# A change to a kernel

A Trainium2 kernel in raw Bass. Each change is traced through the code before it is run; then its result is given, and at the end why.

## The inputs

From the reference program:

~~~python
kernel_name = 'mk_adaln_d1_jaxref_r8_610ca8'
~~~

The reference program's inputs, by name, type and shape:

~~~text
L0_attn_hidden_states: float32 [1, 1024, 512]
L0_attn_scales_q: float32 [4, 4096]
L0_attn_scales_k: float32 [4, 1024]
L0_attn_scales_v: float32 [4, 1024]
L0_attn_scales_o: float32 [32, 512]
L0_attn_qw_q: int32 [512, 4096]
L0_attn_qw_k: int32 [512, 1024]
L0_attn_qw_v: int32 [512, 1024]
L0_attn_qw_o: int32 [4096, 512]
L0_ffn_W_gate: float16 [1792, 512]
L0_ffn_W_up: float16 [1792, 512]
L0_ffn_W_down: float16 [512, 1792]
L0_c: float32 [1, 512]
L0_wmod: float32 [512, 3072]
~~~

## The kernel

This version passes the check below. Parts that the changes do not touch are left out, as marked.

~~~python
from contextlib import ExitStack
from concourse import mybir
ALU = mybir.AluOpType
ACT = mybir.ActivationFunctionType
AX = mybir.AxisListType
F32 = mybir.dt.float32
F32R = mybir.dt.float32r
BF16 = mybir.dt.bfloat16
F16 = mybir.dt.float16
I32 = mybir.dt.int32
P = 128
S, H = 1024, 512
NH, NKV, HD = 32, 8, 128
HPG = NH // NKV
M = 1792
KT = H // P
ST = S // P
QB = 512
NB = S // QB
TPB = QB // P
# ... lines 21 to 23 left out
JWK, JWV, JWQ, JWO = 0, 1, 2, 2 + HPG
SCALE = float(HD) ** -0.5
EPS = 1e-5
# ... lines 27 to 29 left out
def f32(ap):
    return ap.bitcast(F32)
class Allocator:
    def __init__(self, nc, ctx):
        self.nc, self.ctx = nc, ctx
    def sbuf(self, name, shape, dt=F32):
        return self.ctx.enter_context(self.nc.sbuf_tensor(name, shape, dt))
# ... lines 37 to 40 left out
    def psum(self, name, shape, dt=F32):
        return self.ctx.enter_context(self.nc.psum_tensor(name, shape, dt))
    def sem(self, name):
        return self.ctx.enter_context(self.nc.semaphore(name))
class Normalise:
    def __init__(self, al, tag, x, xn, z, shift, scale1, ident, hT_hi, hT_lo):
        self.x, self.xn, self.z, self.shift, self.scale1 = x, xn, z, shift, scale1
        self.ident, self.hT_hi, self.hT_lo = ident, hT_hi, hT_lo
# ... lines 49 to 52 left out
    def use(self, banks, columns=None):
        self.banks = banks
        if columns is not None:
            self.stats, self.mv, self.var, self.std, self.rstd, self.fix = columns
    def tokens_dve(self, dve, b):
        x, mv, var, std, rstd, fix = self.x, self.mv, self.var, self.std, self.rstd, self.fix
        tiles, half = range(b * TPB, (b + 1) * TPB), slice(b * TPB, (b + 1) * TPB)
        for i in tiles:
            dve.bn_stats(self.stats[:, i, :], x[:, i, :]).then_inc(self.stats_done, 1)
        for i in tiles:
            dve.wait_ge(self.stats_done, i + 1)
            dve.bn_aggr(mv[:, i, :], self.stats[:, i, :]).then_inc(self.aggr_done, 1)
        dve.wait_ge(self.aggr_done, (b + 1) * TPB)
        dve.tensor_scalar(var[:, half], mv[:, half, 1], EPS, None, ALU.add).then_inc(self.var_done, 1)
        step = 5 * b
        dve.wait_ge(self.std_done, b + 1)
        dve.reciprocal(rstd[:, half], std[:, half]).then_inc(self.rstd_done, 1)
        dve.wait_ge(self.rstd_done, step + 1)
        dve.tensor_tensor(fix[:, half], rstd[:, half], rstd[:, half], ALU.mult).then_inc(self.rstd_done, 1)
        dve.wait_ge(self.rstd_done, step + 2)
        dve.tensor_tensor(fix[:, half], fix[:, half], var[:, half], ALU.mult).then_inc(self.rstd_done, 1)
        dve.wait_ge(self.rstd_done, step + 3)
        dve.tensor_scalar(fix[:, half], fix[:, half], -0.5, 1.5, ALU.mult, ALU.add).then_inc(self.rstd_done, 1)
        dve.wait_ge(self.rstd_done, step + 4)
        dve.tensor_tensor(rstd[:, half], rstd[:, half], fix[:, half], ALU.mult).then_inc(self.rstd_done, 1)
        dve.wait_ge(self.rstd_done, step + 5)
        for i in tiles:
            dve.tensor_scalar(self.xn[:, i, :], x[:, i, :], mv[:, i, 0:1], rstd[:, i:i + 1],
                              ALU.subtract, ALU.mult).then_inc(self.xn_done, 1)
    def root_act(self, act, b):
        half = slice(b * TPB, (b + 1) * TPB)
        act.wait_ge(self.var_done, b + 1)
        act.activation(self.std[:, half], self.var[:, half], ACT.Sqrt).then_inc(self.std_done, 1)
    def piece_pe(self, pe, n):
        b, kt = n // KT, n % KT
        if kt == 0:
            pe.wait_ge(self.xn_done, (b + 1) * TPB)
        banks = len(self.banks)
        if n >= banks:
            pe.wait_ge(self.modulated, n - banks + 1)
        for t in range(TPB):
            mm = pe.transpose(self.banks[n % banks][:, t * P:(t + 1) * P],
                              self.xn[:, b * TPB + t, kt * P:(kt + 1) * P], self.ident[:, :])
        mm.then_inc(self.turned, 1)
    def piece_act(self, act, n):
        b, kt = n // KT, n % KT
        act.wait_ge(self.turned, n + 1)
        if n >= 2:
            act.wait_ge(self.lo_done, n - 1)
        act.activation(self.z[:, n % 2, :], self.banks[n % len(self.banks)], ACT.Identity,
                       bias=self.shift[:, kt:kt + 1], scale=self.scale1[:, kt:kt + 1]).then_inc(self.modulated, 1)
        act.wait_ge(self.modulated, n + 1)
        act.copy(self.hT_hi[:, kt, b * QB:(b + 1) * QB], self.z[:, n % 2, :]).then_inc(self.hi_done, 1)
    def piece_lo(self, eng, n):
        b, kt = n // KT, n % KT
        c = slice(b * QB, (b + 1) * QB)
        eng.wait_ge(self.hi_done, n + 1)
        eng.tensor_tensor(self.hT_lo[:, kt, c], self.z[:, n % 2, :], f32(self.hT_hi[:, kt, c]),
                          ALU.subtract).then_inc(self.lo_done, 1)
def chunks_of(n):
    b, t = n // (HPG * TPB), n % TPB
    first = n if b == 0 else HPG * TPB + 2 * (n - HPG * TPB)
    width = b * TPB + t + 1
    return [(first + k, TPB * k, min(TPB, width - TPB * k)) for k in range(b + 1)]
# ... lines 117 to 125 left out
def attention_phase(nc, hT_hi, hT_lo, acc, ident, masks, kT_hi, kT_lo, pT_hi, pT_lo, x, z2, norm2, gates, mod_cols, raw,
# ... lines 127 to 130 left out
    with ctx:
        al = Allocator(nc, ctx)
        sbuf, psum, sem = al.sbuf, al.psum, al.sem
        cosT, sinT = sbuf("cosT", [P, S]), sbuf("sinT", [P, S])
        v_hi, v_lo = sbuf("v_hi", [P, ST, HD], F32R), sbuf("v_lo", [P, ST, HD], F32R)
        kv_parts = [al.sbuf_shared(n, [P, KT, HD], [P, H]) for n in ("wk_hi", "wk_lo", "wv_hi", "wv_lo")]
        q_parts = [[al.sbuf_shared(f"wq_{n}{h}", [P, KT, HD], [P, H]) for n in ("hi", "lo")] for h in range(HPG)]
        (wk_hi, wk_lo, wv_hi, wv_lo), kv_places = [x[0] for x in kv_parts], [x[1] for x in kv_parts]
        wq_hi, wq_lo = [x[0][0] for x in q_parts], [x[1][0] for x in q_parts]
# ... lines 140 to 144 left out
        qT_hi, qT_lo = sbuf("qT_hi", [P, 2, QB], F32R), sbuf("qT_lo", [P, 2, QB], F32R)
        swapped, roped = sbuf("swapped", [P, QB]), sbuf("roped", [P, QB])
        cosed, sined = gates[:, 0, :], gates[:, 1, :]
        probs = sbuf("probs", [P, 2, S])
        vT = probs[:, 0, :]
        roped_k = sbuf("roped_k", [P, NB, QB])
        (ctx_hi, w_shift), (ctx_lo, w_scale1) = (al.sbuf_shared(n, [P, HPG, QB]) for n in ("ctx_hi", "ctx_lo"))
        ctx_full = sbuf("ctx_full", [P, QB])
        r_spread = z2
        neg_max = sbuf("neg_max", [P, 2])
        mod_sign, mod_mag = sbuf("mod_sign", [P, 2 * KT]), sbuf("mod_mag", [P, 2 * KT])
        row_sum = sbuf("row_sum", [P, 2, TPB])
        row_recip = sbuf("row_recip", [P, 2, TPB])
        ps = psum("ps", [P, 8, 512])
# ... lines 159 to 182 stand in the diff
        gate_ready, gate_copied = sem("gate_ready"), sem("gate_copied")
        residual_scaled = [sem("residual_scaled_pool"), sem("residual_scaled_dve")]
        residual_added = [sem(f"residual_added{b}") for b in range(NB)]
        tables_loaded = sem("tables_loaded")
        w_loaded = [sem("w_loaded0"), sem("w_loaded1")]
        w_dequant, w_hi_done, w_lo_done = sem("w_dequant"), sem("w_hi_done"), sem("w_lo_done")
        k_proj, k_swapped, k_cos, k_sin, k_roped, k_hi_done, k_lo_done = (
            sem(n) for n in ("k_proj", "k_swapped", "k_cos", "k_sin", "k_roped", "k_hi_done", "k_lo_done"))
        v_proj, v_copied, v_turned, v_hi_done, v_lo_done = (
            sem(n) for n in ("v_proj", "v_copied", "v_turned", "v_hi_done", "v_lo_done"))
        q_proj, q_swapped, q_cos, q_sin, q_roped, q_hi_done, q_lo_done = (
            sem(n) for n in ("q_proj", "q_swapped", "q_cos", "q_sin", "q_roped", "q_hi_done", "q_lo_done"))
        scores_ready, min_ready, probs_ready = sem("scores_ready"), sem("min_ready"), sem("probs_ready")
        turn_ready, turn_hi, turn_lo = sem("turn_ready"), sem("turn_hi"), sem("turn_lo")
        recip_ready, r_turned, r_copied = sem("recip_ready"), sem("r_turned"), sem("r_copied")
        ctx_ready, ctx_scaled, ctx_hi_done, ctx_lo_done = (
            sem(n) for n in ("ctx_ready", "ctx_scaled", "ctx_hi_done", "ctx_lo_done"))
        out_ready, out_added = sem("out_ready"), sem("out_added")
# ... lines 201 to 209 left out
        def jobs_in(g, u, last):
            before = sum(len(x) for x in JOBS_IN[:u])
            jobs = []
            for i, k in enumerate(JOBS_IN[u]):
# ... lines 214 to 220 left out
        def out_tile(g, u, t, first):
            if u == 0:
                return None if first else (1, t, g * ST - TPB + t, CTX)
            if (u - OUT_AT, t) in OUT_SLOTS:
                i = OUT_SLOTS.index((u - OUT_AT, t))
                return 0, i, g * ST + i, PROJ
# ... lines 227 to 237 left out
        def w_parts(k):
            if k == JWK:
                hi, lo = wk_hi, wk_lo
            elif k == JWV:
                hi, lo = wv_hi, wv_lo
            elif k < JWO:
                hi, lo = wq_hi[k - JWQ], wq_lo[k - JWQ]
            else:
                return wo_hi[k - JWO][:, :], wo_lo[k - JWO][:, :]
            return hi[:, :, :].rearrange("p t n -> p (t n)"), lo[:, :, :].rearrange("p t n -> p (t n)")
# ... lines 248 to 253 left out
        def wait_bank(eng, g, kind, number):
            at = USES.index((kind, number))
            if at < 2 and g == 0:
                return
            before, k = USES[at - 2]
            gb = g if at >= 2 else g - 1
            if before == "T":
                eng.wait_ge(turn_lo, gb * CHUNKS + k + 1)
            else:
                eng.wait_ge(r_copied, gb * UNITS + k + 1)
        def chunk(bank, nj):
            return TURN[bank][:, 0:nj * P].rearrange("p (j q) -> p j q", q=P)
# ... lines 266 to 271 stand in the diff
            eng.wait_ge(scaled, count)
            eng.tensor_tensor(acc[:, i, :], acc[:, i, :], x[:, i, :], ALU.add).then_inc(done, 1)
        @block.sync
        def _(sp):
            def load_job(g, k, slot):
                sp.dma_start(w_int[:, slot, :], wjobs[g, k]).then_inc(w_loaded[slot], 16)
                sp.dma_start(w_scale[:, slot, :], sjobs[g, k].partition_broadcast(P)).then_inc(w_loaded[slot], 16)
            def load_x(b, loaded):
                sp.dma_start(x[:, b * TPB:(b + 1) * TPB, :],
                             x_dram[b * QB:(b + 1) * QB, :].rearrange("(t p) n -> p t n", p=P)).then_inc(loaded[b], 16)
            def load_mod2(j):
                col, places, _ = MOD2[j]
                for kt in range(KT):
                    sp.dma_start(places[kt][:, :], wmod_dram[kt * P:(kt + 1) * P, col * H:(col + 1) * H])\
# ... lines 286 to 294 stand in the diff
            load_x(1, x_loaded)
            for k in range(1, AHEAD):
                if k >= 2:
                    sp.wait_ge(w_dequant, k - 1)
                load_job(0, k, k % 2)
                if k == 1:
                    sp.dma_start(cosT[:, :], cos_dram).then_inc(tables_loaded, 16)
                    sp.dma_start(sinT[:, :], sin_dram).then_inc(tables_loaded, 16)
            for g, k, number, slot in all_jobs(0, False)[:2]:
                sp.wait_ge(w_dequant, number - 1)
                load_job(g, k, slot)
            def body(g, first, last):
# ... lines 307 to 309 left out
                for u in range(UNITS):
# ... lines 311 to 314 left out
                    if last and u in MOD2_LOAD:
                        j = MOD2_LOAD.index(u)
                        if j == 0:
                            sp.wait_ge(v_proj, NKV * NB)
                        elif j == 1:
                            sp.wait_ge(mod2_sums, KT)
                        else:
                            sp.wait_ge(q_proj, g * UNITS + HPG + 2 * (j - 1))
                        load_mod2(j)
                if last:
                    sp.wait_ge(ctx_ready, NKV * UNITS)
                    for b in range(NB):
# ... lines 327 to 332 left out
        def _(pool):
            pool.memset(ones[:, :], 1.0).then_inc(ones_ready, 1)
            def w_lo(number, k, slot):
                hi, lo = w_parts(k)
                pool.wait_ge(w_hi_done, number + 1)
                pool.tensor_tensor(lo, w_full[:, slot, :], f32(hi), ALU.subtract).then_inc(w_lo_done, 1)
            def q_add(unit):
                pool.wait_ge(q_sin, unit + 1)
                pool.tensor_tensor(roped[:, :], cosed, sined, ALU.add).then_inc(q_roped, 1)
            def ctx_lo_part(g, u):
# ... lines 343 to 361 stand in the diff
                    if not (last and u == UNITS - 1):
                        pool.wait_ge(q_lo_done, g * UNITS + u + 1)
                        q_add(g * UNITS + u + 1)
                    for w in range(UNITS):
                        if ctx_split_slot(w)[0] == u:
                            ctx_lo_part(g, w)
                    for _, k, number, slot in jobs_in(g, u, last):
                        w_lo(number, k, slot)
                ctx_lo_part(g, UNITS - 2)
                if last:
# ... lines 372 to 381 left out
                    pool.wait_ge(norm2.lo_done, 2)
                    for n in range(2, KT):
                        norm2.piece_lo(pool, n)
            over_groups(body)
        @block.scalar
        def _(act):
            def w_hi(number, k, slot):
                act.wait_ge(w_dequant, number + 1)
                act.copy(w_parts(k)[0], w_full[:, slot, :]).then_inc(w_hi_done, 1)
            def swap_halves(src):
                act.copy(swapped[0:64, :], src[64:128, :])
                return act.copy(swapped[64:128, :], src[0:64, :])
            def q_swap(unit, src):
                act.wait_ge(q_proj, unit + 1)
                swap_halves(src).then_inc(q_swapped, 1)
            def q_hi(unit, u):
                act.wait_ge(q_roped, unit + 1)
                act.copy(qT_hi[:, u % 2, :], roped[:, :]).then_inc(q_hi_done, 1)
            def turn(g, n):
                for c, j0, nj in chunks_of(n):
                    act.wait_ge(turn_ready, g * CHUNKS + c + 1)
                    act.copy(turned_parts(n, j0, nj)[0], chunk(bank_of("T", c), nj)).then_inc(turn_hi, 1)
            def r_copy(g, u):
# ... lines 405 to 407 left out
                act.copy(r_spread[:, u % 2, :], TURN[bank_of("R", u)]).then_inc(r_copied, 1)
            def ctx_hi_part(g, u):
# ... lines 410 to 412 left out
                act.copy(ctx_hi[:, u % HPG, :], ctx_full[:, :]).then_inc(ctx_hi_done, 1)
            def k_swap(g, half):
                act.wait_ge(k_proj, g * NB + half + 1)
                if half:
                    act.wait_ge(k_sin, g * NB + half)
                swap_halves(KEYS[half]).then_inc(k_swapped, 1)
            def k_hi(g, half):
                act.wait_ge(k_roped, g * NB + half + 1)
                act.copy(kT_hi[:, half * QB:(half + 1) * QB], roped_k[:, half, :]).then_inc(k_hi_done, 1)
            def v_copy(g, half):
                act.wait_ge(v_proj, g * NB + half + 1)
                act.copy(vT[:, half * QB:(half + 1) * QB], VALUES[half]).then_inc(v_copied, 1)
            def v_hi_part(g):
                act.wait_ge(v_turned, g + 1)
# ... lines 427 to 457 stand in the diff
                    width = (u // HPG * TPB + t + 1) * P
                    more = not (last and u == UNITS - 1)
                    if t == 0 and more:
                        q_swap(g * UNITS + u + 1, PROJ)
                    if n >= 2:
                        turn(g, n - 2)
                    if u and t == 2:
                        r_copy(g, u - 1)
                    act.wait_ge(min_ready, g * TILES + n + 1)
                    act.activation(probs[:, n % 2, 0:width], SCORES[n % 2][:, 0:width], ACT.Exp,
                                   bias=neg_max[:, n % 2:n % 2 + 1], scale=-1.0,
                                   accum_out=row_sum[:, u % 2, t:t + 1]).then_inc(probs_ready, 1)
                    if t == 1 and more:
                        q_hi(g * UNITS + u + 1, u + 1)
# ... lines 472 to 475 left out
                    if 2 <= t < 2 + len(jobs):
                        _, k, number, slot = jobs[t - 2]
                        w_hi(number, k, slot)
                ctx_hi_part(g, UNITS - 2)
                if not last:
                    k_swap(g + 1, 0)
                    k_swap(g + 1, 1)
                turn(g, TILES - 2)
                if not last:
                    k_hi(g + 1, 0)
                    v_copy(g + 1, 0)
                turn(g, TILES - 1)
                r_copy(g, UNITS - 1)
                if not last:
                    k_hi(g + 1, 1)
                    v_copy(g + 1, 1)
# ... lines 492 to 494 left out
                else:
                    for j in range(2):
                        act.wait_ge(gate_ready, j + 1)
                        act.copy(gates[:, j, :], GATE_ROWS[j]).then_inc(gate_copied, 1)
                    norm2.root_act(act, 0)
                    for n in range(KT):
                        norm2.piece_act(act, n)
# ... lines 502 to 504 left out
        def _(dve):
            def dequant(g, k, number, slot, count):
                dve.wait_ge(w_loaded[slot], count * 32)
                if not (isinstance(number, int) and number < 2):
                    dve.wait_ge(w_lo_done, number - 1)
                dve.scalar_tensor_tensor(out=w_full[:, slot, :], in0=w_int[:, slot, :], scalar=-ZERO,
                                         in1=w_scale[:, slot, :], op0=ALU.add, op1=ALU.mult).then_inc(w_dequant, 1)
            def q_rope(unit, u, src, first=False):
                c = slice(u // HPG * QB, (u // HPG + 1) * QB)
                dve.wait_ge(q_swapped, unit + 1)
                if not first:
                    dve.wait_ge(q_roped, unit)
                dve.scalar_tensor_tensor(out=cosed, in0=src, scalar=-SCALE, in1=cosT[:, c],
                                         op0=ALU.mult, op1=ALU.mult).then_inc(q_cos, 1)
                dve.scalar_tensor_tensor(out=sined, in0=swapped[:, :], scalar=-SCALE, in1=sinT[:, c],
                                         op0=ALU.mult, op1=ALU.mult).then_inc(q_sin, 1)
            def q_lo_part(unit, u):
                dve.wait_ge(q_hi_done, unit + 1)
                dve.tensor_tensor(qT_lo[:, u % 2, :], roped[:, :], f32(qT_hi[:, u % 2, :]),
                                  ALU.subtract).then_inc(q_lo_done, 1)
            def k_rope(g, half):
# ... lines 526 to 528 left out
                dve.tensor_tensor(roped_k[:, half, :], KEYS[half], cosT[:, c], ALU.mult).then_inc(k_cos, 1)
                if not isinstance(g, int) or g:
                    dve.wait_ge(q_roped, g * UNITS + 1)
                dve.tensor_tensor(sined, swapped[:, :], sinT[:, c], ALU.mult).then_inc(k_sin, 1)
                dve.wait_ge(k_cos, i)
                dve.wait_ge(k_sin, i)
                dve.tensor_tensor(roped_k[:, half, :], roped_k[:, half, :], sined, ALU.add).then_inc(k_roped, 1)
                dve.wait_ge(k_roped, i)
            def k_lo_part(g, half):
                c = slice(half * QB, (half + 1) * QB)
                dve.wait_ge(k_hi_done, g * NB + half + 1)
                dve.tensor_tensor(kT_lo[:, c], roped_k[:, half, :], f32(kT_hi[:, c]),
                                  ALU.subtract).then_inc(k_lo_done, 1)
            def v_lo_part(g):
                dve.wait_ge(v_hi_done, g + 1)
                dve.tensor_tensor(v_lo[:, :, :].rearrange("p t d -> p (t d)"), VTURN,
                                  f32(v_hi[:, :, :].rearrange("p t d -> p (t d)")), ALU.subtract).then_inc(v_lo_done, 1)
            def turn(g, n):
                for c, j0, nj in chunks_of(n):
                    hi, lo = turned_parts(n, j0, nj)
                    dve.wait_ge(turn_hi, g * CHUNKS + c + 1)
                    dve.tensor_tensor(lo, chunk(bank_of("T", c), nj), f32(hi), ALU.subtract).then_inc(turn_lo, 1)
            def recip(g, u):
# ... lines 552 to 554 left out
                dve.reciprocal(row_recip[:, u % 2, :], row_sum[:, u % 2, :]).then_inc(recip_ready, 1)
            def ctx_scale(g, u):
# ... lines 557 to 559 left out
                dve.tensor_tensor(ctx_full[:, :], CTX, r_spread[:, u % 2, :], ALU.mult).then_inc(ctx_scaled, 1)
            def out_add(number, tile, src):
                dve.wait_ge(out_ready, number + 1)
                dve.tensor_tensor(acc[:, tile, :], src, acc[:, tile, :], ALU.add).then_inc(out_added, 1)
            def weigh(rows, kt, total, sums, count):
                if kt == 0:
                    dve.tensor_scalar(total, rows, c_silu[:, kt:kt + 1], None, ALU.mult).then_inc(sums, 1)
                else:
                    dve.wait_ge(sums, count)
                    dve.scalar_tensor_tensor(out=total, in0=rows, scalar=c_silu[:, kt:kt + 1], in1=total,
                                             op0=ALU.mult, op1=ALU.add).then_inc(sums, 1)
            def mod2_sum(j, kt):
                _, places, total = MOD2[j]
                dve.wait_ge(mod2_loaded[j], 16 * KT)
                weigh(places[kt][:, :], kt, total, mod2_sums, j * KT + kt)
            def mod2_columns():
                gates, rest = slice(0, 2 * KT), slice(2 * KT, 3 * KT)
                dve.wait_ge(mod2_ready, 1)
                dve.tensor_scalar(mod_sign[:, :], PROJ[:, gates], 0.0, 2.0, ALU.is_ge, ALU.mult).then_inc(mod2_steps, 1)
                dve.tensor_scalar(mod_mag[:, :], PROJ[:, gates], -1.0, None, ALU.mult).then_inc(mod2_steps, 1)
                dve.tensor_copy(mod_cols[:, rest], PROJ[:, rest]).then_inc(mod2_steps, 1)
                dve.tensor_scalar(mod_cols[:, 3 * KT:4 * KT], PROJ[:, 3 * KT:4 * KT], 1.0, None,
                                  ALU.add).then_inc(mod2_steps, 1)
                dve.wait_ge(mod2_steps, 4)
                dve.tensor_tensor(mod_mag[:, :], mod_mag[:, :], PROJ[:, gates], ALU.max).then_inc(mod2_steps, 1)
                dve.wait_ge(mod2_steps, 5)
                dve.tensor_scalar(mod_mag[:, :], mod_mag[:, :], 0.25, None, ALU.max).then_inc(mod2_steps, 1)
# ... lines 587 to 623 stand in the diff
                    u, t = n // TPB, n % TPB
                    width = (u // HPG * TPB + t + 1) * P
                    more = not (last and u == UNITS - 1)
                    if t == 0 and u:
                        recip(g, u - 1)
                    dve.wait_ge(scores_ready, g * TILES + n + 1)
                    dve.tensor_reduce(neg_max[:, n % 2:n % 2 + 1], SCORES[n % 2][:, 0:width], AX.X,
                                      ALU.min).then_inc(min_ready, 1)
                    if pending is not None:
                        b, i, number, bank = pending
                        if first and number == 0:
                            dve.wait_ge(out_added, 1)
                        out_add(number, b * TPB + i, bank)
                    pending = out_tile(g, u, t, first)
                    if t == 0 and more:
                        q_rope(g * UNITS + u + 1, (u + 1) % UNITS, PROJ)
                    if t == 2 and more:
                        q_lo_part(g * UNITS + u + 1, u + 1)
                    jobs = jobs_in(g, u, last)
                    if 1 <= t < 1 + len(jobs):
                        gj, k, number, slot = jobs[t - 1]
                        before = sum(len(x) for x in JOBS_IN[:u]) + t - 1
                        dequant(gj, k, number, slot, AHEAD // 2 + g * (JOBS // 2) + before // 2 + 1)
# ... lines 647 to 666 left out
                dve.tensor_tensor(ctx_lo[:, HPG - 1, :], ctx_full[:, :], f32(ctx_hi[:, HPG - 1, :]),
                                  ALU.subtract).then_inc(ctx_lo_done, 1)
# ... lines 669 to 691 left out
        def _(pe):
            def projected(out, w_hi, w_lo, b, tiles=range(KT)):
                c = slice(b * QB, (b + 1) * QB)
                for kt in tiles:
                    pe.matmul(out, w_hi[:, kt, :], hT_hi[:, kt, c], start=(kt == 0), stop=False)
                    pe.matmul(out, w_hi[:, kt, :], hT_lo[:, kt, c], start=False, stop=False)
                    mm = pe.matmul(out, w_lo[:, kt, :], hT_hi[:, kt, c], start=False, stop=(kt == KT - 1))
                return mm
            def scores(g, n):
# ... lines 701 to 705 left out
                if n == 0:
                    pe.wait_ge(k_lo_done, (g + 1) * NB)
# ... lines 708 to 717 left out
            def turn(g, n):
                pe.wait_ge(probs_ready, g * TILES + n + 1)
                for c, j0, nj in chunks_of(n):
# ... lines 721 to 724 left out
                    for j in range(nj):
                        mm = pe.transpose(TURN[bank_of("T", c)][:, j * P:(j + 1) * P],
                                          probs[:, n % 2, (j0 + j) * P:(j0 + j + 1) * P], ident[:, :])
                    mm.then_inc(turn_ready, 1)
            def turn_recips(g, u):
                pe.wait_ge(recip_ready, g * UNITS + u + 1)
                wait_bank(pe, g, "R", u)
                for t in range(TPB):
                    mm = pe.transpose(TURN[bank_of("R", u)][:, t * P:(t + 1) * P],
                                      row_recip[:, u % 2, t:t + 1].to_broadcast([P, P]), ident[:, :])
                mm.then_inc(r_turned, 1)
            def times_v(g, u, side):
# ... lines 737 to 743 left out
                c = slice(side * 2 * P, (side + 1) * 2 * P)
                tiles = b * TPB + 2 * side + 2
                for j in range(tiles):
                    at = j + TPB * (1 - b)
                    pe.matmul(CTX[:, c], v_hi[:, j, :], pT_hi[:, at, c], start=(j == 0), stop=False)
                    pe.matmul(CTX[:, c], v_hi[:, j, :], pT_lo[:, at, c], start=False, stop=False)
                    mm = pe.matmul(CTX[:, c], v_lo[:, j, :], pT_hi[:, at, c], start=False, stop=(j == tiles - 1))
                if side == 1:
                    mm.then_inc(ctx_ready, 1)
            def project_out(tt, out):
                q = slice(tt * P, (tt + 1) * P)
                for h in range(HPG):
                    pe.matmul(out, ctx_hi[:, h, q], wo_hi[h][:, :], start=(h == 0), stop=False)
                    pe.matmul(out, ctx_hi[:, h, q], wo_lo[h][:, :], start=False, stop=False)
                    mm = pe.matmul(out, ctx_lo[:, h, q], wo_hi[h][:, :], start=False, stop=(h == HPG - 1))
                mm.then_inc(out_ready, 1)
            def keys(g):
                for half in range(NB):
                    projected(KEYS[half], wk_hi, wk_lo, half).then_inc(k_proj, 1)
            def values(g, half):
                if half == 0 and not (isinstance(g, int) and g == 0):
                    pe.wait_ge(probs_ready, g * TILES)
                projected(VALUES[half], wv_hi, wv_lo, half).then_inc(v_proj, 1)
            def turn_values(g):
                pe.wait_ge(v_copied, (g + 1) * NB)
                for j in range(ST):
                    mm = pe.transpose(VTURN[:, j * P:(j + 1) * P], vT[:, j * P:(j + 1) * P], ident[:, :])
                mm.then_inc(v_turned, 1)
            def mod_columns(out, sums, ready):
                for j, rows in enumerate(sums):
                    for kt in range(KT):
# ... lines 775 to 798 stand in the diff
            pe.wait_ge(w_lo_done, AHEAD)
            pe.wait_ge(ctx_lo_done, 1)
            scores(0, 0)
            def output(g, u, t, first):
                tile = out_tile(g, u, t, first)
                if tile is not None:
                    b, i, number, bank = tile
                    if i == 0:
                        pe.wait_ge(ctx_lo_done, 1 + (g * UNITS + HPG if b == 0 else g * UNITS))
# ... lines 808 to 812 left out
            def queries(g, u, t, last):
                quarters = q_quarters(u, t, last)
                if quarters:
                    w = (u + 2) % UNITS
                    if quarters[0] == 0:
# ... lines 818 to 821 left out
                        if u + 2 >= UNITS:
                            k = JWQ + w % HPG
                            number = [x[2] for x in all_jobs(g, last) if x[1] == k][0]
                            pe.wait_ge(w_lo_done, number + 1)
                    mm = projected(PROJ, wq_hi[w % HPG], wq_lo[w % HPG], w // HPG, quarters)
                    if quarters[-1] == KT - 1:
                        mm.then_inc(q_proj, 1)
            def body(g, first, last):
                for n in range(TILES):
# ... lines 831 to 840 left out
                    if u:
                        output(g, u, t, first)
# ... lines 843 to 863 left out
                else:
# ... lines 865 to 867 left out
                    for j in range(2):
                        for kt in range(KT):
                            col = mod_cols[:, j * KT + kt:j * KT + kt + 1]
                            mm = pe.matmul(GATE_ROWS[j][:, kt * P:(kt + 1) * P], col.to_broadcast([P, P]), ident[:, :],
# ... lines 872 to 880 left out
def ffn_phase(nc, hT_hi, hT_lo, x, norm2, gate, raw, loaded, ffn_dram, out_dram):
    ctx = ExitStack()
    with ctx:
        al = Allocator(nc, ctx)
        sbuf, psum, sem = al.sbuf, al.psum, (lambda n: al.sem("ffn_" + n))
# ... lines 886 to 891 left out
        ps = psum("ffn_ps", [P, 8, 512])
        gu_cast, down_cast, gate_up, silued, product, hi_done, lo_done, down = (
# ... lines 894 to 898 left out
        def over_steps(eng, body, first=0, after=None):
# ... lines 900 to 974 left out
        def _(pe):
            for n in range(KT, NB * KT):
                norm2.piece_pe(pe, n)
            def project(b, i, s):
# ... lines 979 to 985 left out
                for a in range(2):
                    for kt in range(KT):
                        pe.matmul(ps[:, 2 * s + a, :], w_gu[s][:, a * KT + kt, :], hT_hi[:, kt, c],
                                  start=(kt == 0), stop=False)
                        mm = pe.matmul(ps[:, 2 * s + a, :], w_gu[s][:, a * KT + kt, :], hT_lo[:, kt, c],
                                       start=False, stop=(kt == KT - 1))
                mm.then_inc(gate_up, 1)
            def project_down(m, s, first=False, last=False):
                pe.wait_ge(lo_done, m + 1)
                for t in range(TPB):
                    q = slice(t * P, (t + 1) * P)
                    pe.matmul(ps[:, 4 + t, :], mid_hi[s][:, q], w_down[s][:, :], start=first, stop=False)
                    mm = pe.matmul(ps[:, 4 + t, :], mid_lo[s][:, q], w_down[s][:, :], start=False, stop=last)
                mm.then_inc(down, 1)
            def body(b, i, s):
# ... lines 1001 to 1004 left out
                first = isinstance(i, int) and i == 0
# ... lines 1006 to 1013 left out
def build(nc, x, wmod, c, wjobs, sjobs, ffn, cos, sin, ident_dram, masks_dram, r_scratch, out):
    ctx = ExitStack()
    with ctx:
        al = Allocator(nc, ctx)
        hT_hi, hT_lo = al.sbuf("hT_hi", [P, KT, S], F32R), al.sbuf("hT_lo", [P, KT, S], F32R)
        acc = al.sbuf("acc", [P, ST, H])
        ident = al.sbuf("ident", [P, P])
        masks = al.sbuf("masks", [P, 2, P], BF16)
        mod_cols = al.sbuf("mod_cols", [P, 4 * KT])
        gates, z2 = al.sbuf("gates", [P, 2, H]), al.sbuf("z2", [P, 2, QB])
# ... lines 1024 to 1078 left out
~~~

## The check

Each version is built for the chip and then run in the instruction-level simulator with its race detector on. The run must end, and the outputs must be finite and agree with the reference within bounds. A version can fail by a data race, a semaphore race, a deadlock, NaN or inf, wrong values, a read of memory that it has not written, or a refusal by the build. The simulator fills memory that was never written with NaN and refuses most reads of bytes that still belong to an earlier tile.

## Change 1, to the kernel above

~~~diff
--- before.py
+++ after.py
@@ -159,24 +159,29 @@
         SCORES = [ps[:, 0:2, :].rearrange("p a n -> p (a n)"), ps[:, 2:4, :].rearrange("p a n -> p (a n)")]
         TURN, CTX, PROJ = [ps[:, 4, :], ps[:, 5, :]], ps[:, 6, :], ps[:, 7, :]
         xn = acc
-        z = probs[:, 0, :].rearrange("p (a n) -> p a n", n=QB)
         mod1_rows = probs[:, 1, :].rearrange("p (a n) -> p a n", n=H)
         c_col, c_silu, ones = sbuf("c_col", [P, KT]), sbuf("c_silu", [P, KT]), sbuf("ones", [P, 1])
         mod1 = sbuf("mod1", [P, 2 * KT])
         columns = [sbuf("ln_" + n, [P, ST, k] if k else [P, ST])
                    for n, k in (("stats", 6), ("mv", 2), ("var", 0), ("std", 0), ("rstd", 0), ("fix", 0))]
-        norm = Normalise(al, "n1_", x, xn, z, mod1[:, 0:KT], mod1[:, KT:2 * KT], ident, hT_hi, hT_lo)
-        norm.use(TURN, columns)
+        ln_stats, ln_mv, ln_var, ln_std, ln_rstd, ln_fix = columns
+        PIECES = [TURN[0], TURN[1], PROJ, ps[:, 3, :]]
+        PIECE_Z = [probs[:, 0, 0:QB], probs[:, 0, QB:S], z2[:, 0, :], z2[:, 1, :]]
         norm2.use(TURN, columns)
         MOD2 = [(2, kv_places, roped_k[:, 0, :]),
                 (5, kv_places, roped_k[:, 1, :]),
                 (3, q_places[0], w_scale[:, 0, :]),
                 (4, q_places[1], w_scale[:, 1, :])]
         MOD2_LOAD, MOD2_SUM = (0, 3, 4, 5), (2, 4, 6, 7)
-        c_loaded, consts_loaded, wmod_loaded = sem("c_loaded"), sem("consts_loaded"), sem("wmod_loaded")
+        c_loaded, consts_loaded = sem("c_loaded"), sem("consts_loaded")
+        shift_loaded, scale_loaded = sem("shift_loaded"), sem("scale_loaded")
+        n1_stats, n1_aggr, n1_var, n1_std, n1_rstd, n1_xn, n1_turned = (
+            sem("n1_" + n) for n in ("stats", "aggr", "var", "std", "rstd", "xn", "turned"))
+        n1_z, n1_hi, n1_lo_even, n1_lo_odd = (sem("n1_" + n) for n in ("z", "hi", "lo_even", "lo_odd"))
+        scale_sums, shift_scaled = sem("scale_sums"), sem("shift_scaled")
         x_loaded = [sem(f"x_loaded{b}") for b in range(NB)]
         silu_done, ones_ready = sem("silu_done"), sem("ones_ready")
-        mod1_sums, mod1_ready, mod1_copied = sem("mod1_sums"), sem("mod1_ready"), sem("mod1_copied")
+        shift_sums, mod1_ready, mod1_copied = sem("shift_sums"), sem("mod1_ready"), sem("mod1_copied")
         mod2_loaded = [sem(f"mod2_loaded{j}") for j in range(len(MOD2))]
         mod2_sums, mod2_ready, mod2_steps = sem("mod2_sums"), sem("mod2_ready"), sem("mod2_steps")
         x_again = [sem(f"x_again{b}") for b in range(NB)]
@@ -266,6 +271,12 @@
         KEYS, VALUES = [ps[:, 0, :], ps[:, 1, :]], [ps[:, 2, :], ps[:, 3, :]]
         GATE_ROWS = [PROJ, TURN[1]]
         VTURN = ps[:, 4:6, :].rearrange("p a n -> p (a n)")
+        def piece_at(n):
+            return n % KT, slice(n // KT * QB, (n // KT + 1) * QB)
+        def piece_lo(eng, n, done):
+            kt, c = piece_at(n)
+            eng.wait_ge(n1_hi, n + 1)
+            eng.tensor_tensor(hT_lo[:, kt, c], PIECE_Z[n % KT], f32(hT_hi[:, kt, c]), ALU.subtract).then_inc(done, 1)
         def gate_tile(eng, i, scaled):
             eng.tensor_tensor(acc[:, i, :], acc[:, i, :], gates[:, 0, :], ALU.mult).then_inc(scaled, 1)
         def add_x(eng, i, scaled, count, done):
@@ -286,9 +297,9 @@
                         .then_inc(mod2_loaded[j], 16)
             sp.dma_start(c_col[:, :], c_dram).then_inc(c_loaded, 16)
             load_x(0, x_loaded)
-            for j, w in enumerate((w_shift, w_scale1)):
+            for j, (w, loaded) in enumerate(((w_shift, shift_loaded), (w_scale1, scale_loaded))):
                 sp.dma_start(w[:, :, :], wmod_dram[:, j * H:(j + 1) * H].rearrange("(t p) n -> p t n", p=P))\
-                    .then_inc(wmod_loaded, 16)
+                    .then_inc(loaded, 16)
             sp.dma_start(ident[:, :], ident_dram).then_inc(consts_loaded, 16)
             sp.dma_start(masks[:, :, :], masks_dram).then_inc(consts_loaded, 16)
             load_job(0, 0, 0)
@@ -343,19 +354,30 @@
                 pool.wait_ge(ctx_hi_done, g * UNITS + u + 1)
                 pool.tensor_tensor(ctx_lo[:, u % HPG, :], ctx_full[:, :], f32(ctx_hi[:, u % HPG, :]),
                                    ALU.subtract).then_inc(ctx_lo_done, 1)
+            for kt in range(1, KT):
+                if kt == 1:
+                    so_far = w_shift[:, 0, :]
+                else:
+                    so_far = mod1_rows[:, 0, :]
+                    pool.wait_ge(shift_sums, kt - 1)
+                pool.wait_ge(shift_scaled, kt + 1)
+                pool.tensor_tensor(mod1_rows[:, 0, :], so_far, w_shift[:, kt, :], ALU.add).then_inc(shift_sums, 1)
             w_lo(0, 0, 0)
-            for n in range(KT):
-                norm.piece_lo(pool, n)
-            for k in (1, 2, 3):
-                w_lo(k, k, k % 2)
-            pool.wait_ge(norm.lo_done, NB * KT)
+            piece_lo(pool, 0, n1_lo_even)
+            piece_lo(pool, 2, n1_lo_even)
+            w_lo(1, 1, 1)
+            w_lo(2, 2, 0)
+            piece_lo(pool, 4, n1_lo_even)
+            piece_lo(pool, 6, n1_lo_even)
+            w_lo(3, 3, 1)
+            pool.wait_ge(n1_lo_odd, KT)
             pool.memset(f32(pT_hi[:, 5, 0:P]), 0.0)
             pool.memset(f32(pT_lo[:, 5, 0:P]), 0.0)
             pool.memset(f32(pT_hi[:, 7, 2 * P:3 * P]), 0.0)
             pool.memset(f32(pT_lo[:, 7, 2 * P:3 * P]), 0.0).then_inc(ctx_lo_done, 1)
-            for k in (4, 5):
-                w_lo(k, k, k % 2)
+            w_lo(4, 4, 0)
             q_add(0)
+            w_lo(5, 5, 1)
             pool.memset(acc[:, :, :], 0.0).then_inc(out_added, 1)
             def body(g, first, last):
                 for u in range(UNITS):
@@ -427,31 +449,42 @@
                 act.copy(v_hi[:, :, :].rearrange("p t d -> p (t d)"), VTURN).then_inc(v_hi_done, 1)
             act.wait_ge(c_loaded, 16)
             act.activation(c_silu[:, :], c_col[:, :], ACT.Silu).then_inc(silu_done, 1)
-            norm.root_act(act, 0)
+            def piece_hi(n):
+                kt, c = piece_at(n)
+                act.wait_ge(n1_z, n + 1)
+                act.copy(hT_hi[:, kt, c], PIECE_Z[n % KT]).then_inc(n1_hi, 1)
+            def root(b):
+                half = slice(b * TPB, (b + 1) * TPB)
+                act.wait_ge(n1_var, b + 1)
+                act.activation(ln_std[:, half], ln_var[:, half], ACT.Sqrt).then_inc(n1_std, 1)
+            root(0)
+            act.wait_ge(silu_done, 1)
+            act.wait_ge(shift_loaded, 16)
+            for kt in range(KT):
+                act.activation(w_shift[:, kt, :], w_shift[:, kt, :], ACT.Copy,
+                               scale=c_silu[:, kt:kt + 1]).then_inc(shift_scaled, 1)
             w_hi(0, 0, 0)
-            act.wait_ge(mod1_copied, 2)
+            root(1)
             for n in range(KT):
-                if n == 2:
-                    norm.root_act(act, 1)
-                norm.piece_act(act, n)
+                piece_hi(n)
             w_hi(1, 1, 1)
-            norm.piece_act(act, KT)
-            norm.piece_act(act, KT + 1)
             w_hi(2, 2, 0)
-            norm.piece_act(act, KT + 2)
-            norm.piece_act(act, KT + 3)
+            for n in range(KT, NB * KT):
+                piece_hi(n)
+            k_swap(0, 0)
             w_hi(3, 3, 1)
-            k_swap(0, 0)
             k_hi(0, 0)
+            act.wait_ge(n1_lo_even, KT)
+            act.wait_ge(n1_lo_odd, KT)
+            v_copy(0, 0)
+            q_swap(0, CTX)
+            w_hi(4, 4, 0)
+            q_hi(0, 0)
             k_swap(0, 1)
-            w_hi(4, 4, 0)
+            w_hi(5, 5, 1)
             k_hi(0, 1)
-            w_hi(5, 5, 1)
-            v_copy(0, 0)
             v_copy(0, 1)
-            q_swap(0, CTX)
             v_hi_part(0)
-            q_hi(0, 0)
             def body(g, first, last):
                 for n in range(TILES):
                     u, t = n // TPB, n % TPB
@@ -587,37 +620,81 @@
                 dve.wait_ge(mod2_steps, 6)
                 dve.scalar_tensor_tensor(out=mod_cols[:, gates], in0=mod_sign[:, :], scalar=-1.0, in1=mod_mag[:, :],
                                          op0=ALU.add, op1=ALU.mult).then_inc(mod2_steps, 1)
-            dve.wait_ge(x_loaded[0], 16)
-            norm.tokens_dve(dve, 0)
+            def token_sums(b):
+                dve.wait_ge(x_loaded[b], 16)
+                for i in range(b * TPB, (b + 1) * TPB):
+                    dve.bn_stats(ln_stats[:, i, :], x[:, i, :]).then_inc(n1_stats, 1)
+                for i in range(b * TPB, (b + 1) * TPB):
+                    dve.wait_ge(n1_stats, i + 1)
+                    dve.bn_aggr(ln_mv[:, i, :], ln_stats[:, i, :]).then_inc(n1_aggr, 1)
+                half = slice(b * TPB, (b + 1) * TPB)
+                dve.wait_ge(n1_aggr, (b + 1) * TPB)
+                dve.tensor_scalar(ln_var[:, half], ln_mv[:, half, 1], EPS, None, ALU.add).then_inc(n1_var, 1)
+            def tokens(b):
+                half, step = slice(b * TPB, (b + 1) * TPB), 5 * b
+                rstd, fix, var = ln_rstd[:, half], ln_fix[:, half], ln_var[:, half]
+                dve.wait_ge(n1_std, b + 1)
+                dve.reciprocal(rstd, ln_std[:, half]).then_inc(n1_rstd, 1)
+                dve.wait_ge(n1_rstd, step + 1)
+                dve.tensor_tensor(fix, rstd, rstd, ALU.mult).then_inc(n1_rstd, 1)
+                dve.wait_ge(n1_rstd, step + 2)
+                dve.tensor_tensor(fix, fix, var, ALU.mult).then_inc(n1_rstd, 1)
+                dve.wait_ge(n1_rstd, step + 3)
+                dve.tensor_scalar(fix, fix, -0.5, 1.5, ALU.mult, ALU.add).then_inc(n1_rstd, 1)
+                dve.wait_ge(n1_rstd, step + 4)
+                dve.tensor_tensor(rstd, rstd, fix, ALU.mult).then_inc(n1_rstd, 1)
+                dve.wait_ge(n1_rstd, step + 5)
+                for i in range(b * TPB, (b + 1) * TPB):
+                    dve.tensor_scalar(xn[:, i, :], x[:, i, :], ln_mv[:, i, 0:1], ln_rstd[:, i:i + 1],
+                                      ALU.subtract, ALU.mult).then_inc(n1_xn, 1)
+            def piece_z(n):
+                kt = n % KT
+                dve.wait_ge(n1_turned, n + 1)
+                if n >= KT:
+                    if n % 2:
+                        dve.wait_ge(n1_lo_odd, (n - KT) // 2 + 1)
+                    else:
+                        dve.wait_ge(n1_lo_even, (n - KT) // 2 + 1)
+                dve.tensor_scalar(PIECE_Z[n % KT], PIECES[n % KT], mod1[:, KT + kt:KT + kt + 1], mod1[:, kt:kt + 1],
+                                  ALU.mult, ALU.add).then_inc(n1_z, 1)
+            token_sums(0)
+            tokens(0)
+            dve.wait_ge(silu_done, 1)
+            dve.wait_ge(scale_loaded, 16)
+            for kt in range(KT):
+                weigh(w_scale1[:, kt, :], kt, mod1_rows[:, 1, :], scale_sums, kt)
             dequant(0, 0, 0, 0, 1)
-            dve.wait_ge(silu_done, 1)
-            dve.wait_ge(wmod_loaded, 32)
-            for kt in range(KT):
-                for j, w in enumerate((w_shift, w_scale1)):
-                    weigh(w[:, kt, :], kt, mod1_rows[:, j, :], mod1_sums, 2 * kt + j - 1)
-            dve.wait_ge(mod1_ready, 1)
+            token_sums(1)
+            dve.wait_ge(mod1_ready, 2)
             dve.tensor_copy(mod1[:, 0:KT], CTX[:, 0:KT]).then_inc(mod1_copied, 1)
             dve.tensor_scalar(mod1[:, KT:2 * KT], CTX[:, KT:2 * KT], 1.0, None, ALU.add).then_inc(mod1_copied, 1)
-            dve.wait_ge(x_loaded[1], 16)
-            norm.tokens_dve(dve, 1)
+            dve.wait_ge(mod1_copied, 2)
+            piece_z(0)
+            piece_z(1)
+            piece_z(2)
+            piece_lo(dve, 1, n1_lo_odd)
+            piece_z(3)
+            piece_lo(dve, 3, n1_lo_odd)
             dequant(0, 1, 1, 1, 1)
-            dve.wait_ge(norm.lo_done, KT)
-            norm.piece_lo(dve, KT)
+            tokens(1)
             dequant(0, 2, 2, 0, 2)
-            norm.piece_lo(dve, KT + 1)
-            norm.piece_lo(dve, KT + 2)
+            dve.wait_ge(tables_loaded, 32)
+            for n in (KT, KT + 1):
+                piece_z(n)
+            piece_lo(dve, KT + 1, n1_lo_odd)
+            for n in (KT + 2, KT + 3):
+                piece_z(n)
+            piece_lo(dve, KT + 3, n1_lo_odd)
             dequant(0, 3, 3, 1, 2)
-            norm.piece_lo(dve, KT + 3)
-            dve.wait_ge(tables_loaded, 32)
             k_rope(0, 0)
             k_lo_part(0, 0)
             dequant(0, 4, 4, 0, 3)
+            q_rope(0, 0, CTX, first=True)
+            q_lo_part(0, 0)
+            dequant(0, 5, 5, 1, 3)
             k_rope(0, 1)
             k_lo_part(0, 1)
-            dequant(0, 5, 5, 1, 3)
-            q_rope(0, 0, CTX, first=True)
             v_lo_part(0)
-            q_lo_part(0, 0)
             def body(g, first, last):
                 pending = None
                 for n in range(TILES):
@@ -775,24 +852,44 @@
                         mm = pe.matmul(out[:, j * KT + kt:j * KT + kt + 1], rows[:, kt * P:(kt + 1) * P], ones[:, :],
                                        start=True, stop=True)
                 mm.then_inc(ready, 1)
+            def pieces(b):
+                pe.wait_ge(n1_xn, (b + 1) * TPB)
+                for n in range(b * KT, (b + 1) * KT):
+                    kt = n % KT
+                    if b:
+                        pe.wait_ge(n1_z, n - KT + 1)
+                    for t in range(TPB):
+                        mm = pe.transpose(PIECES[kt][:, t * P:(t + 1) * P], xn[:, b * TPB + t, kt * P:(kt + 1) * P],
+                                          ident[:, :])
+                    mm.then_inc(n1_turned, 1)
+            def wait_piece(n):
+                if n % 2:
+                    pe.wait_ge(n1_lo_odd, n // 2 + 1)
+                else:
+                    pe.wait_ge(n1_lo_even, n // 2 + 1)
+            pe.wait_ge(consts_loaded, 32)
+            pieces(0)
             pe.wait_ge(ones_ready, 1)
-            pe.wait_ge(mod1_sums, 2 * KT)
-            mod_columns(CTX, [mod1_rows[:, j, :] for j in range(2)], mod1_ready)
-            pe.wait_ge(consts_loaded, 32)
-            for n in range(KT + 2):
-                norm.piece_pe(pe, n)
+            pe.wait_ge(shift_sums, KT - 1)
+            mod_columns(CTX[:, 0:KT], [mod1_rows[:, 0, :]], mod1_ready)
+            pe.wait_ge(scale_sums, KT)
+            mod_columns(CTX[:, KT:2 * KT], [mod1_rows[:, 1, :]], mod1_ready)
             pe.wait_ge(w_lo_done, 1)
-            pe.wait_ge(norm.lo_done, KT)
-            projected(KEYS[0], wk_hi, wk_lo, 0).then_inc(k_proj, 1)
-            for n in range(KT + 2, NB * KT):
-                norm.piece_pe(pe, n)
-            pe.wait_ge(norm.lo_done, NB * KT)
-            projected(KEYS[1], wk_hi, wk_lo, 1).then_inc(k_proj, 1)
+            for kt in range(KT):
+                wait_piece(kt)
+                mm = projected(KEYS[0], wk_hi, wk_lo, 0, [kt])
+            mm.then_inc(k_proj, 1)
+            pieces(1)
             pe.wait_ge(w_lo_done, 2)
             values(0, 0)
+            pe.wait_ge(w_lo_done, 3)
+            pe.wait_ge(mod1_copied, 2)
+            projected(CTX, wq_hi[0], wq_lo[0], 0).then_inc(q_proj, 1)
+            for kt in range(KT):
+                wait_piece(KT + kt)
+                mm = projected(KEYS[1], wk_hi, wk_lo, 1, [kt])
+            mm.then_inc(k_proj, 1)
             values(0, 1)
-            pe.wait_ge(w_lo_done, 3)
-            projected(CTX, wq_hi[0], wq_lo[0], 0).then_inc(q_proj, 1)
             pe.wait_ge(w_lo_done, 4)
             projected(PROJ, wq_hi[1], wq_lo[1], 0).then_inc(q_proj, 1)
             turn_values(0)
~~~

### Trace

1. The hunks in order.
   - Setup: the `norm` object goes. `PIECES` is PSUM banks 4, 5, 7, 3; `PIECE_Z` is both halves of `probs[:, 0, :]` and both of `z2`. The `n1_*`, `shift_*` and `scale_*` semaphores are new.
   - Helpers: `piece_at` and `piece_lo`.
   - Sync: `wmod_loaded` splits into `shift_loaded` and `scale_loaded`.
   - Pool: shift sum added, low parts of even pieces, new `w_lo` order.
   - Scalar: scales `w_shift` in place, high parts, k/q/v order changed.
   - Vector: `token_sums`, `tokens`, `piece_z`, odd low parts, q rope before the second k rope.
   - Tensor: `pieces(b)`, `mod_columns` in two calls, key projection per kt, q projection into `CTX` moved up.

2. Constants: KT=4, TPB=4, NB=2, so there are 8 pieces. `AHEAD` is not printed, but six dequants, and a last count of 3 per slot, agree with 6.

3. Is the shift row summed from finished data? ACT waits `silu_done` 1 and `shift_loaded` 16, then scales slices 0 to 3. Pool kt=1 waits `shift_scaled` 2 and adds slices 0 and 1. Trips kt=2 and 3 wait `shift_sums` 1 and 2, and `shift_scaled` 3 and 4. The final count is 3, and PE waits `KT - 1` = 3. The scale row goes through `weigh` with counts 1, 2, 3, and PE waits 4. The rows are the halves of `probs[:, 1, :]`, apart from `PIECE_Z`. Each load semaphore has one DMA, so 16 means landed.

4. Do two `mod_columns` calls in bank 6 spoil each other? Each column is a single start/stop matmul. The Trainium skill's PSUM page says the first-matmul flag clears written-bits, not data, so columns 0 to 3 survive. DVE waits `mod1_ready` 2, one increment per call, before reading `CTX`. The later q projection into `CTX` waits `mod1_copied` 2. No two engines meet in that bank.

5. Bank reuse by pieces. `pieces(0)` writes 4, 5, 7, 3. `pieces(1)` at n=4 waits `n1_z` 1, and at n=7 waits 4, hence after the DVE read of the same bank. `values(0, 1)` writes bank 3 after `wait_piece(7)`, that is `n1_lo_odd` 4, which follows high part 7 and z 7. `PROJ`, bank 7, comes later still, after `n1_lo_even` 4. `VTURN`, banks 4 and 5, waits `v_copied` 2, behind the same chain.

6. Can z be overwritten early? `piece_z(4)` waits `n1_lo_even` 1, and 5 waits odd 1; 6 and 7 wait for 2. Pool does 0, 2, 4, 6 and DVE 1, 3, 5, 7, so the counts name the right pieces. Each low part waits `n1_hi` n+1, so ACT's read is over too. `v_copy(0, 0)` overwrites the first half of `probs[:, 0, :]` after both counts reach 4. `r_copy`, writing `z2`, is later on that ACT queue. Each semaphore has one incrementing engine.

7. Operands of `piece_z`: one PSUM tensor and two fp32 [P, 1] scalars, SBUF output, legal on VectorE. DVE waits `mod1_copied` 2 before the first, which covers the same-engine read of `mod1`. Multiplying by scale plus one and adding shift keeps the formula. Pool's operands are all SBUF. The ACT Copy takes its scale per partition, which the ScalarE page allows.

8. Token statistics: `n1_rstd` goes 1 to 5, then step=5 gives 6 to 10; each dependent op waits. `root(1)` waits `n1_var` 2, raised by `token_sums(1)`, which precedes the wait for `mod1_ready`. `tokens(1)` needs `n1_std` 2, and ACT does `root(1)` before any piece. No cycle appears.

9. Deadlock, middle part. DVE `piece_lo` 3 needs high parts 0 to 3, which wait for z 0 to 3 and stand behind `w_hi(0)` and `root(1)` on ACT; dequant 0 and `token_sums(1)` precede the pieces on DVE. Dequant 2 needs `w_lo_done` 1: Pool's `w_lo(0)` needs only `w_hi(0)`. ACT's `w_hi(1)` and `w_hi(2)` need dequants 1 and 2, both ahead of z 4 on DVE. z 4 needs `n1_turned` 5, so PE must finish `KEYS[0]`: pieces 0 to 3 and `w_lo_done` 1. Pool reaches pieces 4 and 6 after `w_lo(2)`. This runs through.

10. Deadlock, last part. Dequant 3 needs `w_lo_done` 2. ACT's `k_swap(0, 0)` precedes `w_hi(3)`, and DVE's `k_rope(0, 0)` follows dequant 3. `q_swap` needs `q_proj` 1, behind `w_lo_done` 3. ACT's `w_hi(4)` needs dequant 4, ahead of `q_rope`. Pool's `q_add(0)` follows `w_lo(4)`. DVE's `q_lo_part` needs `q_hi`, then dequant 5 needs `w_lo_done` 4. `w_hi(5)` needs dequant 5, ahead of `k_rope(0, 1)`. PE's second key projection waits only for the pieces. All advance.

11. Does `k_rope(0, 1)` overwrite `sined` while Pool's `q_add(0)` reads it? For g=0 the `q_roped` wait is skipped. But `q_lo_part(0, 0)` stands before it and waits `q_hi_done` 1; ACT's `q_hi` waits `q_roped` 1. That orders the write. In the other direction, `q_rope(0, first=True)` follows `dve.wait_ge(k_roped, i)` of half 0.

12. `swapped`: `q_swap(0)` follows `k_hi(0, 0)`, hence `k_roped` 1. `k_swap(0, 1)` waits only `k_proj` 2 and `k_sin` 1 itself, but `q_hi(0, 0)` ahead of it implies `q_sin` 1. The body's `q_swap(1)` follows `k_hi(0, 1)`, hence the second rope.

13. `v_lo_part` is now DVE's last prologue op, while `wait_bank` returns at once for the first two uses. Can PE turn into bank 4 under that read? `turn` waits `probs_ready` 1; exp 0 waits `min_ready` 1; that reduce follows `v_lo_part` on DVE's strict FIFO. The bank is free by then.

14. Pool's memsets formerly waited for all eight low parts. Now `n1_lo_odd` 4 implies piece 7 transposed, so every `xn` and `x` read is over, and Pool itself did the even parts. Clearing `acc`, which is `xn`, is therefore ordered.

15. The sync loop binds `loaded` as a local. The printed `load_x` has its own parameter of that name. Whether left-out sync lines use an outer `loaded` cannot be seen. The left-out lines of `k_rope` and `times_v` are unseen too.

16. Nothing printed fails. The riskiest new access is the write of `sined` by `k_rope(0, 1)`, closed by `dve.wait_ge(q_hi_done, unit + 1)`, with the move of `v_lo_part` next. Residual doubt lies with the left-out lines. The forecast is a pass.

Verdict before the run: it passes the check (chance of passing: 85 in 100).

### Result

The version passed the check. It also gave the right result on a Trainium2 chip.

## Why change 1 passed

A near version failed with a data race:

~~~text
PsumBankConflict: PSUM bank conflict (core 0): DVE READ(ps) and the earlier Activation READ(ps) both use PSUM bank 4, partitions 0-31, and nothing orders them: the earlier instruction is Activation instruction #9 and engine DVE is only synchronized with Activation instructions through #6.
Prior Instruction I-854 : ACT Activation wait:S[n1_turned]>=1 out=[dt.float32r@hT_hi_set:[[4096, 128], [1, 512]]] in=[dt.float32@ps_set+2048:[[4096, 128], [1, 512]], dt.float32@mod1_set:[[8, 128], [1, 1]], dt.float32@mod1_set+4:[[8, 128], [1, 1]], 0] func=ActivationFunctionType.Identity  update:S[n1_hi]++1
[cut]
~~~

From that version to this one:

~~~diff
--- before.py
+++ after.py
@@ -166,5 +166,5 @@
                    for n, k in (("stats", 6), ("mv", 2), ("var", 0), ("std", 0), ("rstd", 0), ("fix", 0))]
         ln_stats, ln_mv, ln_var, ln_std, ln_rstd, ln_fix = columns
-        PIECES = [TURN[0], TURN[1], ps[:, 1, :], ps[:, 3, :]]
+        PIECES = [TURN[0], TURN[1], PROJ, ps[:, 3, :]]
         PIECE_Z = [probs[:, 0, 0:QB], probs[:, 0, QB:S], z2[:, 0, :], z2[:, 1, :]]
         norm2.use(TURN, columns)
@@ -276,5 +276,4 @@
         def piece_lo(eng, n, done):
             kt, c = piece_at(n)
-            eng.wait_ge(n1_z, n + 1)
             eng.wait_ge(n1_hi, n + 1)
             eng.tensor_tensor(hT_lo[:, kt, c], PIECE_Z[n % KT], f32(hT_hi[:, kt, c]), ALU.subtract).then_inc(done, 1)
@@ -377,7 +376,7 @@
             pool.memset(f32(pT_hi[:, 7, 2 * P:3 * P]), 0.0)
             pool.memset(f32(pT_lo[:, 7, 2 * P:3 * P]), 0.0).then_inc(ctx_lo_done, 1)
-            for k in (4, 5):
-                w_lo(k, k, k % 2)
+            w_lo(4, 4, 0)
             q_add(0)
+            w_lo(5, 5, 1)
             pool.memset(acc[:, :, :], 0.0).then_inc(out_added, 1)
             def body(g, first, last):
@@ -453,7 +452,6 @@
             def piece_hi(n):
                 kt, c = piece_at(n)
-                act.wait_ge(n1_turned, n + 1)
-                act.activation(hT_hi[:, kt, c], PIECES[n % KT], ACT.Identity, bias=mod1[:, kt:kt + 1],
-                               scale=mod1[:, KT + kt:KT + kt + 1]).then_inc(n1_hi, 1)
+                act.wait_ge(n1_z, n + 1)
+                act.copy(hT_hi[:, kt, c], PIECE_Z[n % KT]).then_inc(n1_hi, 1)
             def root(b):
                 half = slice(b * TPB, (b + 1) * TPB)
@@ -468,5 +466,4 @@
             w_hi(0, 0, 0)
             root(1)
-            act.wait_ge(mod1_copied, 2)
             for n in range(KT):
                 piece_hi(n)
@@ -861,5 +858,4 @@
                     kt = n % KT
                     if b:
-                        pe.wait_ge(n1_hi, n - KT + 1)
                         pe.wait_ge(n1_z, n - KT + 1)
                     for t in range(TPB):
~~~

The riskiest place is the evacuation of each transposed piece from PSUM. In the near version two engines read that bank. ACT's `piece_hi` ran `act.activation(hT_hi[:, kt, c], PIECES[n % KT], ...)` after `act.wait_ge(n1_turned, n + 1)`, while DVE's `piece_z` reads `PIECES[n % KT]` behind the same semaphore. Both could start once the transpose ended and `mod1_copied` reached 2, a wait that they also share.

The message shows this. I-854 waits `S[n1_turned]>=1` and reads `ps_set+2048`; 2048 / 512 = bank 4, so it is piece 0. The DVE partner is not printed; `piece_z(0)` is likely.

The deciding rule is in the message and on the Trainium skill's PSUM page: two engines may not use one bank and quadrant at once, and two reads count. That page reports the read pair raising the error on trn2.

In this version `act.copy(hT_hi[:, kt, c], PIECE_Z[n % KT])` reads SBUF after `act.wait_ge(n1_z, n + 1)`. DVE alone reads the piece banks while they hold pieces. PE's reuse of a bank therefore needs only `pe.wait_ge(n1_z, n - KT + 1)`, and dropping its `n1_hi` wait is sound: piece 4 waits for 1, piece 7 for 4.

The trace in hindsight. The forecast was right. Steps 5 and 6 carried it. Step 5 ties PE's reuse to `n1_z`, and step 6 covers the z buffers; the recounted waits of 1, 1, 2, 2 for pieces 4 to 7 hold. Neither step says that DVE is the only reader of the piece banks, which is the property the near version lacked. Step 16 ranked the write of `sined` highest instead. Step 15 left lines of `k_rope` and `times_v` and any outer `loaded` open; the pass settles these for the simulator, and the reported correct chip result agrees for that run.

To carry over. When a change moves the reading of a PSUM bank between engines, list every reader of that bank and find the wait that orders each pair, two reads included; a shared wait on the producer does not order them.
